# A change to a kernel

A Trainium2 kernel in raw Bass. Each change is traced through the code before it is run; then its result is given, and at the end why.

## The inputs

From the reference program:

~~~python
kernel_name = 'mk_decoder_postln_d2_seqx_r8_3e023a'
~~~

The reference program's inputs, by name, type and shape:

~~~text
x: float32 [4, 512, 128]
ctx_1024: float32 [4, 77, 128]
L0_attn_ln_gamma: float32 [128]
L0_attn_ln_beta: float32 [128]
L0_attn_Wq: float32 [128, 1024]
L0_attn_Wk: float32 [128, 1024]
L0_attn_Wv: float32 [128, 1024]
L0_attn_Wo: float32 [1024, 128]
L0_xattn_Wq: float32 [128, 1024]
L0_xattn_bq: float32 [1024]
L0_xattn_Wk: float32 [128, 1024]
L0_xattn_bk: float32 [1024]
L0_xattn_Wv: float32 [128, 1024]
L0_xattn_bv: float32 [1024]
L0_xattn_Wo: float32 [1024, 128]
L0_xattn_bo: float32 [128]
L0_xattn_ln_gamma: float32 [128]
L0_xattn_ln_beta: float32 [128]
L0_ffn_router_w: float32 [8, 128]
L0_ffn_w1: float32 [8, 512, 128]
L0_ffn_b1: float32 [8, 512]
L0_ffn_w2: float32 [8, 128, 512]
L0_ffn_b2: float32 [8, 128]
L1_attn_Wq: float32 [128, 1024]
L1_attn_Wk: float32 [128, 1024]
L1_attn_Wv: float32 [128, 1024]
L1_attn_Wg: float32 [128, 1024]
L1_attn_Wa: float32 [128, 16]
L1_attn_ba: float32 [16]
L1_attn_Wo: float32 [1024, 128]
L1_attn_gn_w: float32 [1024]
L1_attn_gn_b: float32 [1024]
L1_xattn_Wq: float32 [128, 512]
L1_xattn_Wk: float32 [128, 512]
L1_xattn_Wv: float32 [128, 512]
L1_xattn_Wo: float32 [512, 128]
L1_xattn_bo: float32 [128]
L1_ffn_Wr: float32 [128, 8]
L1_ffn_br: float32 [8]
L1_ffn_W1: float32 [8, 128, 256]
L1_ffn_b1: float32 [8, 256]
L1_ffn_W2: float32 [8, 256, 128]
L1_ffn_b2: float32 [8, 128]
~~~

## The kernel

This version passes the check below. Parts that the changes do not touch are left out, as marked.

~~~python
from contextlib import ExitStack
import concourse.bass as bass
from concourse import mybir
P = 128
ALU = mybir.AluOpType
ACT = mybir.ActivationFunctionType
AX = mybir.AxisListType.X
F32 = mybir.dt.float32
BF16 = mybir.dt.bfloat16
U32 = mybir.dt.uint32
F32R = mybir.dt.float32r
NB = 4
S = 512
NT = S // P
D = 128
DH = 64
C = 77
H = 16
NPAIR = H // 2
HX1 = 8
E = 8
FT0 = 4
FT1 = 2
EPS = 1e-5
UNITS = H * NT
PB, PC, PD, PE_, PF = 4, 8, 12, 16, 20
WORKS = 24
WORK = 27296
PW = H * C + P - C + 1
COLS = {}
# ... lines 31 to 35 left out
NCOLS = _n
ROWS = {"xg": (0, 128), "xb": (128, 256), "ba": (256, 272), "br": (272, 280)}
NROWS = 280
CONSTS = {"ident": (0, 128), "upto": (128, 256), "after": (256, 384), "block": (384, 512), "iota": (512, 520),
          "sel": (520, 536), "mask": (536, 1048), "heads": (1048, 1050)}
NCONSTS = 1050
def decoder(nc, T):
    with ExitStack() as ctx:
        def sb(name, shape, dt=F32):
            return ctx.enter_context(nc.sbuf_tensor(name, shape, dt))
        sems = {}
        def sem(name):
            if name not in sems:
                sems[name] = ctx.enter_context(nc.semaphore(name))
            return sems[name]
        bank = [ctx.enter_context(nc.psum_tensor(f"bank{i}", [P, S], F32)) for i in range(8)]
        x_all = sb("x_all", [P, NB * NT, D])
        xT_all = sb("xT_all", [P, NB, S])
        yT = sb("yT", [P, S])
        res = sb("res", [P, NT, D])
        OT = sb("OT", [P, NPAIR, S])
        W0 = sb("W0", [P, 8192])
# ... lines 58 to 72 left out
        with nc.sbuf_tensor("split", [P, 12 * S], F32R) as split:
            pass
        work = sb("work", [P, WORK])
        HALF = (slice(0, DH), slice(DH, P))
        def col(name, i=0):
            return cols[:, COLS[name][0] + i:COLS[name][0] + i + 1]
        ident = cst[:, 0:128]
        upto = cst[:, 128:256]
        after = cst[:, 256:384]
        block = cst[:, 384:512]
        iota = cst[:, 512:520]
        def carve(at, n, count=1):
            return [work[:, at + i * n:at + (i + 1) * n] for i in range(count)], at + n * count
        (xn,), a = carve(12 * S, S)
        xnT = [W1[:, 4096 + i * S:4096 + (i + 1) * S] for i in range(2)]
        q1A, q2A, k1A = ([split[:, (4 * i + j) * S:(4 * i + j + 1) * S] for j in range(4)] for i in range(3))
# ... lines 89 to 130 left out
        spl_m = sb("spl_m", [16, S], BF16)
        def v3(ap, n):
            return ap.rearrange("p (n k) -> p n k", n=n)
        wqA, wkA, wvA, woA = (W0[:, i * 1024:(i + 1) * 1024] for i in range(4))
        wqB, wkB, wvB, woB = (W1[:, i * 1024:(i + 1) * 1024] for i in range(4))
        w1C, w2C = W0[:, 0:4096], W0[:, 4096:8192]
        wqD, wkD, wvD, wgD, woD = (W1[:, i * 1024:(i + 1) * 1024] for i in range(5))
        wqE, wkE, wvE, woE = (W0[:, i * 512:(i + 1) * 512] for i in range(4))
        w1F, w2F = W1[:, 0:2048], W1[:, 2048:4096]
        ctxT = sb("ctxT", [P, NB * C])
        def out_w(ph):
            return {0: woA, 1: woB, 3: woD, 4: woE}[ph]
        def o_slot(w, p):
            if w // NB == 3:
                s = (8 * (w % NB) + p) % 12
                return OT[:, s, :] if s < 8 else oxD[s - 8]
            return OT[:, p, :]
        CROSS = {1: dict(n="B", w0=PB, np=NPAIR, wq=wqB, wk=wkB, wv=wvB, bias=True),
                 4: dict(n="E", w0=PE_, np=HX1 // 2, wq=wqE, wk=wkE, wv=wvE, bias=False)}
        MOE = {2: dict(n="C", w0=PC, ft=FT0, w1=w1C, w2=w2C, b1="b1_0", r=0, func=ACT.Gelu),
               5: dict(n="F", w0=PF, ft=FT1, w1=w1F, w2=w2F, b1="b1_1", r=1, func=ACT.Relu)}
        TAIL = {0: (10, 15, 16, 16, 22), 1: (1, 3, 4, 5, 8), 2: (3, 5, 6, 8, 11), 3: (4, 5, 6, 6, 7),
                4: (1, 3, 4, 5, 8), 5: (3, 5, 6, 8, 11)}
        def cross_tail(tail, w0, u):
            for b in range(NB - 1):
                k = u - 4 * b - 6
                if 0 <= k < 4:
                    for s in range(2 * k, 2 * k + 2):
                        tail(w0 + b, s)
        def tail_steps(w):
            if w // NB in (1, 4) and w % NB < NB - 1:
                return (0, 2, 4, 5, 6)
            return (0, 1, 2, 2, 3) if w == PD - 1 else TAIL[min((w + 1) // NB, 5)]
        def out_pieces(w):
            return 4 if w < NB - 1 else 1
        y_ready, yT_ready, yt_ready = sem("y_ready"), sem("yT_ready"), sem("yt_ready")
        x_ready, xTp_ready, xT_ready = sem("x_ready"), sem("xTp_ready"), sem("xT_ready")
        dve_chain, act_chain, pool_chain = sem("dve_chain"), sem("act_chain"), sem("pool_chain")
        dma_in = {k: sem("dma_" + k) for k in ("x", "small", "A", "B", "C", "D", "E", "F", "out")}
        consts_ready = sem("consts_ready")
        def loaded(eng, what, n=1):
            eng.wait_ge(dma_in[what], 16 * n)
        DMA_COUNT = {"x": 4, "small": 7, "A": 4, "B": 5, "C": 2, "D": 5, "E": 4, "F": 2}
        ENDS = {0: [("a_pv", 32), ("a_o", 32)],
# ... lines 175 to 178 left out
        def enter(eng, ph):
            for name, value in ENDS[ph - 1]:
                eng.wait_ge(sem(name), value)
        owner = {}
        where = {}
        def take(pe, i, reader, value):
            if i in owner:
                s, n = owner[i]
                pe.wait_ge(s, n)
            owner[i] = (reader, value)
            return bank[i]
        turn = [0]
        def take_next(pe, key, reader, value):
            i = 6 + turn[0] % 2
            turn[0] += 1
            where[key] = bank[i]
            return take(pe, i, reader, value)
        block_ctx = ctx.enter_context(nc.Block())
        @block_ctx.sync
        def _(sp):
            sp.dma_start(x_all[:, 0:4, :], T["x"][0].rearrange("(t p) d -> p t d", p=P)).then_inc(dma_in["x"], 16)
            sp.dma_start(cst[:, 0:520], T["consts"][:, 0:520]).then_inc(dma_in["small"], 16)
            sp.dma_start(work[:, 26000:26530], T["consts"][:, 520:1050]).then_inc(dma_in["small"], 16)
# ... lines 202 to 204 left out
            for b in range(1, NB):
                sp.dma_start(x_all[:, 4 * b:4 * b + 4, :], T["x"][b].rearrange("(t p) d -> p t d", p=P))\
                    .then_inc(dma_in["x"], 16)
            sp.dma_start(v3(woA, 8), T["L0_attn_Wo"].rearrange("(n p) d -> p n d", p=P)).then_inc(dma_in["A"], 16)
# ... lines 209 to 233 left out
            for b in range(NB):
                sp.wait_ge(x_ready, PF + b + 1)
                sp.dma_start(T["out"][b].rearrange("(t p) d -> p t d", p=P), x_all[:, 4 * b:4 * b + 4, :])\
                    .then_inc(dma_in["out"], 16)
            sp.wait_ge(dma_in["out"], 16 * NB)
        @block_ctx.tensor
        def _(pe):
            mm = nc.tensor.matmul
            def tail(w, s, last=False):
                ph = w // NB
                at = tail_steps(w)
                k, pieces = s - at[0], out_pieces(w)
                if 0 <= k < pieces and ph in (0, 1, 3, 4):
                    n = 4 if ph == 4 else 8
                    if k == 0:
                        pe.wait_ge(sem({0: "a_o", 1: "B_o", 3: "d_og", 4: "E_o"}[ph]), n * (w % NB + 1))
                        take_next(pe, ("y", w), yT_ready, w + 1)
                    for p in range(k * n // pieces, (k + 1) * n // pieces):
                        m = mm(where["y", w][:, :], out_w(ph)[:, p * P:(p + 1) * P], o_slot(w, p),
                               start=(p == 0), stop=(p == n - 1))
                    if k == pieces - 1:
                        m.then_inc(y_ready, 1)
                if s == at[1]:
                    pe.wait_ge(yT_ready, w + 1)
                    out = take_next(pe, ("yt", w), sem("sum_done"), w + 1)
                    for t in range(NT):
                        m = nc.tensor.transpose(out[:, t * P:(t + 1) * P], yT[:, t * P:(t + 1) * P], ident)
                    m.then_inc(yt_ready, 1)
                if s == at[4] and w < PF:
                    pe.wait_ge(x_ready, w + 1)
                    out = take_next(pe, ("xT", w), xT_ready, w + 1)
                    b = w % NB
                    for t in range(NT):
                        m = nc.tensor.transpose(out[:, t * P:(t + 1) * P], x_all[:, 4 * b + t, :], ident)
                    m.then_inc(xTp_ready, 1)
            def a_norm_T(b):
                pe.wait_ge(sem("a_xn"), b + 1)
                out = take_next(pe, ("a_xn", b), sem("a_xnT"), b + 1)
                for t in range(NT):
                    m = nc.tensor.transpose(out[:, t * P:(t + 1) * P], v3(xn, NT)[:, t, :], ident)
                m.then_inc(sem("a_xnp"), 1)
            def a_v(b, hf, t):
                n = 8 * b + 4 * hf + t
                pe.wait_ge(sem("a_xnT"), b + 1)
                out = take_next(pe, ("a_v", n), sem("a_vs"), n + 1)
                mm(out[:, :], xnT[b % 2][:, t * P:(t + 1) * P], wvA[:, hf * S:(hf + 1) * S], start=True, stop=True)\
                    .then_inc(sem("a_vp"), 1)
            def a_qk(g, w, ready, done):
                b, p = g // 8, g % 8
                pe.wait_ge(sem("a_xnT"), b + 1)
                out = take_next(pe, (ready, g), sem(done), g + 1)
                mm(out[:, :], w[:, p * P:(p + 1) * P], xnT[b % 2], start=True, stop=True).then_inc(sem(ready), 1)
            def a_scores(u):
                g, hh, t = u // 8, (u // 4) % 2, u % 4
                if u % 8 == 0:
                    pe.wait_ge(sem("a_qs"), g + 1)
                    pe.wait_ge(sem("a_qd"), g + 1)
                    pe.wait_ge(sem("a_ks"), g + 1)
                out = take(pe, u % 3, sem("a_e"), u + 1)
                i = 2 * (g % 2) + hh
                k = k1A[i]
                mm(out[:, :], q1A[i][:, t * P:(t + 1) * P], k, start=True, stop=False)
                mm(out[:, :], q2A[i][:, t * P:(t + 1) * P], k, start=False, stop=True).then_inc(sem("a_s"), 1)
            def a_turn(u):
                pe.wait_ge(sem("a_n"), u + 1)
                out = take(pe, 3 + u % 2, sem("a_pt"), u + 1)
                for k in range(NT):
                    m = nc.tensor.transpose(out[:, k * P:(k + 1) * P], pA[u % 5][:, k * P:(k + 1) * P], ident)
                m.then_inc(sem("a_t"), 1)
            def a_out(g, k):
                b, p = g // 8, g % 8
                if k == 0:
                    pe.wait_ge(sem("a_pt"), 8 * g + 8)
                    pe.wait_ge(sem("a_vs"), 8 * b + 4 * (p // 4) + 4)
                    take(pe, 5, sem("a_o"), g + 1)
                for hh in range(2):
                    m = mm(bank[5][hh * DH:(hh + 1) * DH, :], v3(vA[p // 4], NT)[:, k, (2 * (p % 4) + hh) * DH:(2 * (p % 4) + hh + 1) * DH],
                           v3(ptA[(2 * g + hh) % 4], NT)[:, k, :], start=(k == 0), stop=(k == NT - 1))
                if k == NT - 1:
                    m.then_inc(sem("a_pv"), 1)
            loaded(pe, "small", 7)
            loaded(pe, "A", 4)
            a_norm_T(0)
            a_qk(0, wkA, "a_kp", "a_ke")
            a_qk(0, wqA, "a_qp", "a_qe")
            for t in range(NT):
                a_v(0, 0, t)
            NU = NB * UNITS
            for u in range(NU + 9):
                b, s, g, j = u // UNITS, u % UNITS, u // 8, u % 8
                if u < NU:
                    if b:
                        tail(b - 1, s)
                    if s == 24 and b + 1 < NB:
                        a_norm_T(b + 1)
                    if j == 0 and g + 1 < 32:
                        a_qk(g + 1, wkA, "a_kp", "a_ke")
                    if j == 1 and g + 1 < 32:
                        a_qk(g + 1, wqA, "a_qp", "a_qe")
                    if 48 <= s < 56 and s % 2 and b + 1 < NB:
                        a_v(b + 1, 0, (s - 48) // 2)
                    if 16 <= s < 24 and s % 2:
                        a_v(b, 1, (s - 16) // 2)
                    a_scores(u)
                if 4 <= u < NU + 4:
                    a_turn(u - 4)
                if u >= 13:
                    h, k = divmod(u - 13, 8)
                    if k < NT and h < 32:
                        a_out(h, k)
            def cross_kv(c):
                n = c["n"]
                for p in range(c["np"]):
                    out = take_next(pe, (n + "k", p), sem(n + "_ks"), p + 1)
                    mm(out[:, 0:NB * C], c["wk"][:, p * P:(p + 1) * P], ctxT[:, :], start=True, stop=True)\
                        .then_inc(sem(n + "_kp"), 1)
                nh = c["np"] * P // S
                for i in range(NB * nh):
                    b, hf = i // nh, i % nh
                    out = take_next(pe, (n + "v", i), sem(n + "_vs"), i + 1)
                    mm(out[0:C, :], ctxT[:, b * C:(b + 1) * C], c["wv"][:, hf * S:(hf + 1) * S], start=True, stop=True)\
                        .then_inc(sem(n + "_vp"), 1)
            def cross_q(c, b):
                n, np_ = c["n"], c["np"]
                pe.wait_ge(xT_ready, c["w0"] - NB + b + 1)
                for p in range(np_):
                    k = np_ * b + p
                    out = take_next(pe, (n + "q", k), sem(n + "_qs"), k + 1)
                    mm(out[:, :], c["wq"][:, p * P:(p + 1) * P], xT_all[:, b, :], start=True, stop=True)\
                        .then_inc(sem(n + "_qp"), 1)
            def cross_scores(c, b, t):
# ... lines 365 to 370 left out
                for p in range(np_):
# ... lines 372 to 374 left out
                    m = mm(out[:, (p % 3) * 2 * C:(p % 3 + 1) * 2 * C],
                           v3(qTB, NPAIR)[:, p, t * P:(t + 1) * P], kd, start=True, stop=True)
                m.then_inc(sem(n + "_s"), 1)
            def cross_turn(c, b, t):
                n, np_ = c["n"], c["np"]
                u = NT * b + t
                nq = np_ * 2 // 4
                pe.wait_ge(sem(n + "_n"), u + 1)
                for q in range(nq):
                    k = nq * u + q
                    out = take(pe, 3 + k % 2, sem(n + "_pt"), k + 1)
                    for i in range(4):
                        h = 4 * q + i
                        m = nc.tensor.transpose(out[:, i * P:(i + 1) * P], pB[u % 3][:, h * C:h * C + P], ident)
                    m.then_inc(sem(n + "_t"), 1)
            def cross_out(c, b):
# ... lines 391 to 395 left out
                for p in range(np_):
                    k = np_ * b + p
                    out = take_next(pe, (n + "o", k), sem(n + "_o"), k + 1)
                    for hh in range(2):
                        h = 2 * p + hh
                        m = mm(out[hh * DH:(hh + 1) * DH, :], v3(vcB, NB)[:, b, h * DH:(h + 1) * DH],
                               v3(ptB, H)[:, h, :], start=True, stop=True)
                    m.then_inc(sem(n + "_pv"), 1)
            def cross(ph):
# ... lines 405 to 425 left out
            def moe_logits(m_, b):
                n, r = m_["n"], m_["r"]
                pe.wait_ge(xT_ready, m_["w0"] - NB + b + 1)
                out = take_next(pe, (n + "lg", b), sem(n + "_lg"), b + 1)
                for t in range(NT):
                    m = mm(out[:, t * E:(t + 1) * E], xT_all[:, b, t * P:(t + 1) * P], rw[:, r * E:(r + 1) * E],
                           start=True, stop=True)
                m.then_inc(sem(n + "_lgp"), 1)
            def moe_wT(m_, b):
                n = m_["n"]
                pe.wait_ge(sem(n + "_wt"), b + 1)
                out = take_next(pe, (n + "wT", b), sem(n + "_sel"), b + 1)
                for t in range(NT):
                    m = nc.tensor.transpose(out[0:E, t * P:(t + 1) * P], rt[:, 11, t, :], ident)
                m.then_inc(sem(n + "_wTp"), 1)
            def moe_h(m_, i):
                n, steps = m_["n"], E * m_["ft"]
                b, s = i // steps, i % steps
                pe.wait_ge(xT_ready, m_["w0"] - NB + b + 1)
                out = take(pe, i % 3, sem(n + "_h"), i + 1)
                mm(out[:, :], m_["w1"][:, s * P:(s + 1) * P], xT_all[:, b, :], start=True, stop=True)\
                    .then_inc(sem(n + "_hp"), 1)
# ... lines 448 to 452 left out
                def contract(i):
                    b, k = i // steps, i % steps
                    if k == 0:
                        take(pe, 5, yT_ready, m_["w0"] + b + 1)
                        mm(bank[5][:, :], b2[:, r, :], wT_C[0:E, (b % 2) * S:(b % 2 + 1) * S], start=True, stop=False)
                    pe.wait_ge(sem(n + "_hw"), i + 1)
                    m = mm(bank[5][:, :], m_["w2"][:, k * D:(k + 1) * D], hwC[i % 3], start=False, stop=(k == steps - 1))
                    if k == steps - 1:
                        m.then_inc(y_ready, 1)
                    else:
                        m.then_inc(sem(n + "_c"), 1)
# ... lines 464 to 486 left out
            def d_alpha(b):
                pe.wait_ge(xT_ready, PC + b + 1)
                out = take_next(pe, ("d_al", b), sem("d_z"), b + 1)
                for t in range(NT):
                    m = mm(out[:, t * H:(t + 1) * H], xT_all[:, b, t * P:(t + 1) * P], rw[:, 16:32], start=True, stop=True)
                m.then_inc(sem("d_al"), 1)
            def d_sums(b):
                pe.wait_ge(sem("d_sp"), b + 1)
                out = take_next(pe, ("d_LT", b), sem("d_lsel"), b + 1)
                for t in range(NT):
                    m = mm(out[0:H, t * P:(t + 1) * P], v3(spD[3], NT)[:, t, :], upto, start=True, stop=True)
                m.then_inc(sem("d_LT"), 1)
                out = take_next(pe, ("d_lc", b), sem("d_lcs"), b + 1)
                mm(out[:, 0:64], upto, spD[3], start=True, stop=True)
                mm(out[:, 64:128], after, spD[3], start=True, stop=True).then_inc(sem("d_lcp"), 1)
            def d_v(b, hf, t):
                n = 8 * b + 4 * hf + t
                out = take_next(pe, ("d_v", n), sem("d_vs"), n + 1)
                mm(out[:, :], xT_all[:, b, t * P:(t + 1) * P], wvD[:, hf * S:(hf + 1) * S], start=True, stop=True)\
                    .then_inc(sem("d_vp"), 1)
            def d_decays(g):
# ... lines 508 to 515 left out
                for hh in range(2):
                    out = take(pe, 1 - hh, sem("d_dm"), 2 * g + hh + 1)
                    mm(out[:, :], sel[:, 2 * p + hh:2 * p + hh + 1].to_broadcast([P, P]), lsel_b[b % 2],
                       start=True, stop=False)
                    mm(out[:, :], ident_b[:, :], mask[:, :], start=False, stop=True).then_inc(sem("d_la"), 1)
            def d_proj(g, i):
                b, p = g // 8, g % 8
                pe.wait_ge(xT_ready, PC + b + 1)
                reader = (sem("d_silu"), 2 * g + i + 1) if i < 2 else (sem("d_th"), g + 1)
                out = take_next(pe, ("d_p", g, i), *reader)
                mm(out[:, :], (wqD, wkD, wgD)[i][:, p * P:(p + 1) * P], xT_all[:, b, :], start=True, stop=True)\
                    .then_inc(sem("d_gp_" if i == 2 else "d_pp"), 1)
            def d_scores(g):
                pe.wait_ge(sem("d_qb"), g + 1)
                for c2 in range(2):
                    out = take(pe, 2 + c2, sem("d_at"), 2 * g + c2 + 1)
                    for c in (2 * c2, 2 * c2 + 1):
                        m = mm(out[:, (c % 2) * 256:(c % 2 + 1) * 256], kTD[g % 2][:, c * P:(c + 1) * P],
                               qbD[g % 2][:, c * 256:(c + 1) * 256], start=True, stop=True)
                    m.then_inc(sem("d_s"), 1)
            def d_kturn(g):
                pe.wait_ge(sem("d_silu"), 2 * g + 2)
                out = take(pe, 4, sem("d_kd"), g + 1)
                for c in range(NT):
                    m = nc.tensor.transpose(out[:, c * P:(c + 1) * P], kTD[g % 2][:, c * P:(c + 1) * P], ident)
                m.then_inc(sem("d_kt"), 1)
            def d_state(g):
                b, p = g // 8, g % 8
                pe.wait_ge(sem("d_kd"), g + 1)
                pe.wait_ge(sem("d_vs"), 8 * b + 4 * (p // 4) + 4)
                out = take(pe, 4, sem("d_st"), g + 1)
                for c in range(NT - 1):
                    m = mm(out[:, c * P:(c + 1) * P], kdD[g % 2][:, c * P:(c + 1) * P],
                           v3(vD[p // 4], NT)[:, c, (p % 4) * P:(p % 4 + 1) * P], start=True, stop=True)
                m.then_inc(sem("d_dl"), 1)
# ... lines 551 to 566 left out
            def d_mean(k, i):
                pe.wait_ge(sem("d_gs"), 2 * k + i + 1)
                out = take_next(pe, ("d_gn", 2 * k + i), sem("d_gr"), 2 * k + i + 1)
                src = gnD[0][:, 4 * (k % 2):4 * (k % 2) + 4] if i == 0 else gnD[2][:, 0:4]
                mm(out[:, 0:4], block, src, start=True, stop=True).then_inc(sem("d_gp"), 1)
            def phase_d():
                loaded(pe, "D", DMA_COUNT["D"])
# ... lines 574 to 621 left out
        def _(act):
            A = nc.scalar.activation
            chain = [0]
            def link(ins):
                chain[0] += 1
                ins.then_inc(act_chain, 1)
                act.wait_ge(act_chain, chain[0])
            def tail(w, s):
                ph, b = w // NB, w % NB
                at = tail_steps(w)
                if s == at[0] + out_pieces(w) - 1:
                    act.wait_ge(y_ready, w + 1)
                    if w:
                        act.wait_ge(yt_ready, w)
                    src = bank[5] if ph in (2, 5) else where["y", w]
                    if ph in (1, 4):
                        A(yT[:, :], src[:, :], ACT.Identity, bias=col("bo0" if ph == 1 else "bo1")).then_inc(yT_ready, 1)
                    else:
                        A(yT[:, :], src[:, :], ACT.Copy).then_inc(yT_ready, 1)
                if s == at[4] and w < PF:
                    act.wait_ge(xTp_ready, w + 1)
                    A(xT_all[:, b, :], where["xT", w][:, :], ACT.Copy).then_inc(xT_ready, 1)
            def a_norm_T(b):
                act.wait_ge(sem("a_xnp"), b + 1)
                if b >= 2:
                    act.wait_ge(sem("a_kp"), 8 * (b - 1))
                    act.wait_ge(sem("a_vp"), 8 * (b - 1))
                A(xnT[b % 2], where["a_xn", b][:, :], ACT.Identity, bias=col("ln_b"), scale=col("ln_g"))\
                    .then_inc(sem("a_xnT"), 1)
            def a_v(b, hf, t):
                n = 8 * b + 4 * hf + t
                act.wait_ge(sem("a_vp"), n + 1)
                if b and t == 0:
                    act.wait_ge(sem("a_pv"), 8 * b - 8 + 4 * hf + 4)
                A(v3(vA[hf], NT)[:, t, :], where["a_v", n][:, :], ACT.Copy).then_inc(sem("a_vs"), 1)
            def a_evac(g, proj, dst, free, done, scale):
                act.wait_ge(sem(proj), g + 1)
                if g:
                    act.wait_ge(sem(free), g)
                A(dst, where[proj, g][:, :], ACT.Copy, scale=scale).then_inc(sem(done), 1)
            def a_k(g):
                a_evac(g, "a_kp", ktA, "a_ks", "a_ke", 1.0)
            def a_q(g):
                if g:
                    act.wait_ge(sem("a_qd"), g)
                a_evac(g, "a_qp", qtA, "a_qs", "a_qe", 0.125)
            def a_qdup(g, hh):
                act.wait_ge(sem("a_qe"), g + 1)
                if g >= 2:
                    act.wait_ge(sem("a_s"), 8 * (g - 1))
                m = A(q2A[2 * (g % 2) + hh][HALF[1 - hh], :], qtA[HALF[hh], :], ACT.Copy)
                if hh:
                    m.then_inc(sem("a_qd"), 1)
            def a_exp(u):
                act.wait_ge(sem("a_mx"), u + 1)
                if u >= 5:
                    act.wait_ge(sem("a_t"), u - 4)
                A(pA[u % 5], bank[u % 3][:, :], ACT.Exp, bias=nmax[:, u % 8:u % 8 + 1],
                  accum_out=rsum[0][:, u % 8:u % 8 + 1]).then_inc(sem("a_e"), 1)
            def a_pt(u):
                h = u // 4
                act.wait_ge(sem("a_t"), u + 1)
                if u >= 16 and u % 8 == 0:
                    act.wait_ge(sem("a_pv"), u // 8 - 1)
                A(v3(ptA[h % 4], NT)[:, :, (u % 4) * P:(u % 4 + 1) * P], v3(bank[3 + u % 2][:, :], NT), ACT.Copy)\
                    .then_inc(sem("a_pt"), 1)
            loaded(act, "small", 7)
            a_norm_T(0)
            a_k(0)
            a_q(0)
            a_qdup(0, 0)
            a_qdup(0, 1)
            for t in range(NT):
                a_v(0, 0, t)
            NU = NB * UNITS
            for u in range(NU + 4):
                b, s, g, j = u // UNITS, u % UNITS, u // 8, u % 8
                if u < NU:
                    if b:
                        tail(b - 1, s)
                    if s == 24 and b + 1 < NB:
                        a_norm_T(b + 1)
                    if 48 <= s < 56 and s % 2 and b + 1 < NB:
                        a_v(b + 1, 0, (s - 48) // 2)
                    if 16 <= s < 24 and s % 2:
                        a_v(b, 1, (s - 16) // 2)
                    a_exp(u)
                    if g + 1 < 32:
                        if j == 0:
                            a_k(g + 1)
                        if j == 1:
                            a_q(g + 1)
                        if j in (3, 4):
                            a_qdup(g + 1, j - 3)
                if u >= 4:
                    a_pt(u - 4)
            def cross_v(c):
                n = c["n"]
                nh = c["np"] * P // S
                act.wait_ge(sem(n + "_zero"), 2)
                for i in range(NB * nh):
                    act.wait_ge(sem(n + "_vp"), i + 1)
                    b, hf = i // nh, i % nh
                    A(v3(vcB, NB)[0:C, b, hf * S:(hf + 1) * S], where[n + "v", i][0:C, :], ACT.Copy)\
                        .then_inc(sem(n + "_vs"), 1)
            def cross_q(c, b):
# ... lines 728 to 730 left out
                for p in range(np_):
                    k = np_ * b + p
                    act.wait_ge(sem(n + "_qp"), k + 1)
                    src = where[n + "q", k][:, :]
                    if c["bias"]:
                        i = A(v3(qTB, NPAIR)[:, p, :], src, ACT.Identity, bias=col("bq", p))
                    else:
                        i = A(v3(qTB, NPAIR)[:, p, :], src, ACT.Copy)
                    i.then_inc(sem(n + "_qs"), 1)
            def cross_exp(c, b, t):
                n = c["n"]
                u = NT * b + t
                hs = 2 * c["np"]
                act.wait_ge(sem(n + "_sub"), u + 1)
                p = pB[u % 3][:, 0:hs * C]
                A(p, p, ACT.Exp, scale=0.125).then_inc(sem(n + "_e"), 1)
            def cross_pt(c, b, t):
                n = c["n"]
                nq = c["np"] * 2 // 4
                u = NT * b + t
                if t == 0 and b:
                    act.wait_ge(sem(n + "_pv"), c["np"] * b)
                for q in range(nq):
                    k = nq * u + q
                    act.wait_ge(sem(n + "_t"), k + 1)
                    A(v3(ptB, H)[:, 4 * q:4 * q + 4, t * P:(t + 1) * P], v3(bank[3 + k % 2][:, :], NT), ACT.Copy)\
                        .then_inc(sem(n + "_pt"), 1)
# ... lines 758 to 778 left out
            def moe_exp(m_, b):
                n = m_["n"]
                act.wait_ge(sem(n + "_d"), b + 1)
                if n == "C":
                    A(lnv[:, 4, :], lnv[:, 3, :], ACT.Exp).then_inc(sem(n + "_e"), 1)
                else:
                    A(rt[:, 2, :, :], rt[:, 1, :, :], ACT.Exp).then_inc(sem(n + "_e"), 1)
# ... lines 786 to 800 left out
            def d_softplus(b):
                act.wait_ge(sem("d_az"), b + 1)
                link(A(spD[2], spD[1], ACT.Exp, scale=-1.0))
                A(spD[2], spD[2], ACT.Ln, bias=1.0).then_inc(sem("d_ln"), 1)
            def d_kdec(b):
                act.wait_ge(sem("d_lcs"), b + 1)
                if b >= 2:
                    act.wait_ge(sem("d_kd"), 8 * (b - 1))
                A(kdecD[b % 2], lcD[b % 2][:, 64:128], ACT.Exp, scale=-1.0).then_inc(sem("d_kdec"), 1)
            def d_v(b, hf, t):
                n = 8 * b + 4 * hf + t
                act.wait_ge(sem("d_vp"), n + 1)
                if b and t == 0:
                    act.wait_ge(sem("d_pv"), 8 * b - 8 + 4 * hf + 4)
                A(v3(vD[hf], NT)[:, t, :], where["d_v", n][:, :], ACT.Copy).then_inc(sem("d_vs"), 1)
# ... lines 816 to 833 left out
            def d_tanh(g, i):
                src = where["d_p", g, i][:, :]
                if i < 2:
                    act.wait_ge(sem("d_pp"), 2 * g + i + 1)
                    if g:
                        act.wait_ge(sem("d_silu"), 2 * g - 1 + i)
                    A(tqD[i], src, ACT.Tanh, scale=0.5).then_inc(sem("d_tq"), 1)
                else:
                    act.wait_ge(sem("d_gp_"), g + 1)
                    if g >= 8:
                        act.wait_ge(sem("d_og"), g - 7)
                    A(thD[g % 8], src, ACT.Tanh, scale=0.5).then_inc(sem("d_th"), 1)
            def d_o(g):
                act.wait_ge(sem("d_pv"), g + 1)
                act.wait_ge(sem("d_bs"), g + 1)
                if g >= 12:
                    act.wait_ge(y_ready, PD + (g - 12) // 8 + 1)
                elif g == 0:
                    act.wait_ge(y_ready, PB + 4)
                A(o_slot(PD + g // 8, g % 8), bank[5][:, :], ACT.Copy).then_inc(sem("d_o"), 1)
# ... lines 854 to 890 left out
            for s in range(32):
                tail(WORKS - 1, s)
        @block_ctx.vector
        def _(dve):
            V = nc.vector
            chain = [0]
            def link(ins):
                chain[0] += 1
                ins.then_inc(dve_chain, 1)
                dve.wait_ge(dve_chain, chain[0])
            def ln_stats(src):
                for t in range(NT):
                    i = V.bn_stats(bn[:, t, :], src[:, t, :])
                link(i)
                for t in range(NT):
                    i = V.bn_aggr(mv[:, t, :], bn[:, t, :])
                link(i)
                link(V.tensor_scalar(lnv[:, 0, :], mv[:, :, 1], EPS, None, ALU.add))
            def rsqrt(var, tmp, y):
                link(V.tensor_scalar(tmp.bitcast(U32), var.bitcast(U32), 1, None, ALU.logical_shift_right))
                link(V.tensor_scalar(y.bitcast(U32), tmp.bitcast(U32), -1.0, 1597463007.0, ALU.mult, ALU.add))
                for _ in range(4):
                    link(V.tensor_tensor(tmp, y, y, ALU.mult))
                    link(V.scalar_tensor_tensor(out=tmp, in0=tmp, scalar=-0.5, in1=var, op0=ALU.mult, op1=ALU.mult))
                    link(V.scalar_tensor_tensor(out=y, in0=tmp, scalar=1.5, in1=y, op0=ALU.add, op1=ALU.mult))
            def ln_apply(src, dst):
                rsqrt(lnv[:, 0, :], lnv[:, 2, :], lnv[:, 1, :])
                for t in range(NT):
                    i = V.tensor_scalar(dst[:, t, :], src[:, t, :], mv[:, t, 0:1], lnv[:, 1, t:t + 1],
                                        ALU.subtract, ALU.mult)
                return i
            def tail(w, s):
                ph, b = w // NB, w % NB
                at = tail_steps(w)
                x = x_all[:, 4 * b:4 * b + 4, :]
                if s == at[1]:
                    dve.wait_ge(yt_ready, w + 1)
                    V.tensor_tensor(res[:, :, :], x, v3(where["yt", w][:, :], NT), ALU.add).then_inc(sem("sum_done"), 1)
                    dve.wait_ge(sem("sum_done"), w + 1)
                    ln_stats(res)
                if ph == 1:
                    if s == at[2]:
                        link(ln_apply(res, res))
                        g, bb = (rows[:, ROWS[k][0]:ROWS[k][1]].unsqueeze(1).to_broadcast([P, NT, D]) for k in ("xg", "xb"))
                        link(V.tensor_tensor(res[:, :, :], res[:, :, :], g, ALU.mult))
                        link(V.tensor_tensor(res[:, :, :], res[:, :, :], bb, ALU.add))
                        link(V.tensor_tensor(res[:, :, :], res[:, :, :], x, ALU.add))
                        ln_stats(res)
                    if s == at[3]:
                        ln_apply(res, x).then_inc(x_ready, 1)
                elif s == at[2]:
                    ln_apply(res, x).then_inc(x_ready, 1)
            def split_rows(src, n, dst):
                link(V.tensor_copy(dst[0:n, :], src))
                link(V.tensor_tensor(spl_r[0:n, :], src, dst[0:n, :], ALU.subtract))
                link(V.tensor_copy(spl_m[0:n, :], spl_r[0:n, :]))
                V.tensor_copy(dst[32:32 + n, :], spl_m[0:n, :])
                return V.tensor_tensor(dst[64:64 + n, :], spl_r[0:n, :], spl_m[0:n, :], ALU.subtract)
            def a_split(g, step):
                for hh in range(2):
                    i, own, other = 2 * (g % 2) + hh, HALF[hh], HALF[1 - hh]
                    if step == 1:
                        if hh == 0:
                            dve.wait_ge(sem("a_ke"), g + 1)
                            if g >= 2:
                                dve.wait_ge(sem("a_s"), 8 * (g - 1))
                        m = V.tensor_copy(k1A[i][own, :], ktA[own, :])
                    if step == 2:
                        m = V.tensor_tensor(k1A[i][other, :], ktA[own, :], k1A[i][own, :].bitcast(F32), ALU.subtract)
                    if step == 3:
                        if hh == 0:
                            dve.wait_ge(sem("a_qe"), g + 1)
                        m = V.tensor_copy(q1A[i][own, :], qtA[own, :])
                    if step == 4 + hh:
                        m = V.tensor_tensor(q2A[i][own, :], qtA[own, :], q1A[i][own, :].bitcast(F32), ALU.subtract)
                    if step == 6:
                        m = V.tensor_copy(q1A[i][other, :], q2A[i][own, :].bitcast(F32))
                if step == 2:
                    m.then_inc(sem("a_ks"), 1)
                elif step == 6:
                    m.then_inc(sem("a_qs"), 1)
                elif step != 4:
                    link(m)
            def a_max(u):
                dve.wait_ge(sem("a_s"), u + 1)
                if u >= 8:
                    dve.wait_ge(sem("a_e"), u - 7)
                V.tensor_reduce(nmax[:, u % 8:u % 8 + 1], bank[u % 3][:, :], AX, ALU.max, negate=True)\
                    .then_inc(sem("a_mx"), 1)
            def a_norm(u):
                r = slice(u % 8, u % 8 + 1)
                dve.wait_ge(sem("a_e"), u + 1)
                if u >= 8:
                    dve.wait_ge(sem("a_n"), u - 7)
                V.reciprocal(rsum[1][:, r], rsum[0][:, r]).then_inc(sem("a_r"), 1)
            def a_o(g):
                b = g // 8
                dve.wait_ge(sem("a_pv"), g + 1)
                if b and g % 8 == 0:
                    dve.wait_ge(y_ready, b)
                V.tensor_copy(OT[:, g % 8, :], bank[5][:, :]).then_inc(sem("a_o"), 1)
            loaded(dve, "small", 7)
            V.tensor_copy(ident_b[:, :], ident)
            V.tensor_copy(sel[:, :], work[:, 26000:26016])
            V.tensor_copy(heads[:, :], work[:, 26528:26530])
            V.tensor_copy(mask[:, :], work[:, 26016:26528]).then_inc(consts_ready, 1)
            loaded(dve, "x", 4)
            ln_stats(x_all[:, 0:4, :])
            ln_apply(x_all[:, 0:4, :], v3(xn, NT)).then_inc(sem("a_xn"), 1)
            for step in range(1, 7):
                a_split(0, step)
            NU = NB * UNITS
            for u in range(NU + 1):
                b, s, g, j = u // UNITS, u % UNITS, u // 8, u % 8
                if u < NU:
                    if b:
                        tail(b - 1, s)
                    if b + 1 < NB and s == 22:
                        ln_stats(x_all[:, 4 * b + 4:4 * b + 8, :])
                    if b + 1 < NB and s == 23:
                        dve.wait_ge(sem("a_xnp"), b + 1)
                        ln_apply(x_all[:, 4 * b + 4:4 * b + 8, :], v3(xn, NT)).then_inc(sem("a_xn"), 1)
                    a_max(u)
                if 1 <= u < NU + 1:
                    a_norm(u - 1)
                if 1 <= j <= 6 and g + 1 < 32:
                    a_split(g + 1, j)
                if j == 1 and g >= 2:
                    a_o(g - 2)
            a_o(30)
            a_o(31)
            def cross_k(c):
                n = c["n"]
                dve.wait_ge(sem(n + "_zero"), 1)
                kd = kdB.rearrange("p (q b h c) -> p q b h c", q=NPAIR, b=NB, h=2)
                for p in range(c["np"]):
                    dve.wait_ge(sem(n + "_kp"), p + 1)
                    src = where[n + "k", p]
                    for hh in range(2):
                        r = slice(hh * DH, (hh + 1) * DH)
                        s_ = src[r, 0:NB * C].rearrange("p (b c) -> p b c", b=NB)
                        if c["bias"]:
                            i = V.tensor_scalar(kd[r, p, :, hh, :], s_, col("bk", p)[r, :], None, ALU.add)
                        else:
                            i = V.tensor_copy(kd[r, p, :, hh, :], s_)
                    i.then_inc(sem(n + "_ks"), 1)
            def cross_sub(c, b, t):
                n, np_ = c["n"], c["np"]
                u = NT * b + t
                dve.wait_ge(sem(n + "_s"), u + 1)
# ... lines 1041 to 1051 left out
            def cross_norm(c, b, t):
                n, hs = c["n"], 2 * c["np"]
                u = NT * b + t
                dve.wait_ge(sem(n + "_e"), u + 1)
                p = v3(pB[u % 3][:, 0:hs * C], hs)
                if u < 3:
                    dve.wait_ge(sem(n + "_zero"), 3)
                link(V.tensor_reduce(statB[2][:, 0:hs], p, AX, ALU.add))
                link(V.reciprocal(statB[3][:, 0:hs], statB[2][:, 0:hs]))
                V.tensor_tensor(p, p, statB[3][:, 0:hs].unsqueeze(2).to_broadcast([P, hs, C]), ALU.mult)\
                    .then_inc(sem(n + "_n"), 1)
            def cross_o(c, b):
# ... lines 1064 to 1066 left out
                for p in range(np_):
                    k = np_ * b + p
                    dve.wait_ge(sem(n + "_pv"), k + 1)
                    src = where[n + "o", k][:, :]
                    if c["bias"]:
                        i = V.tensor_scalar(OT[:, p, :], src, col("bv", p), None, ALU.add)
                    else:
                        i = V.tensor_copy(OT[:, p, :], src)
                    i.then_inc(sem(n + "_o"), 1)
            def cross(ph):
# ... lines 1077 to 1094 left out
            def bc(ap):
                return ap.to_broadcast([P, 4, 8])
            def moe_route1(m_, b):
                n = m_["n"]
                dve.wait_ge(sem(n + "_lgp"), b + 1)
                lg = rt[:, 0, :, :]
                src = v3(where[n + "lg", b][:, 0:4 * E], 4)
                if n == "C":
                    V.tensor_copy(lg, src).then_inc(sem(n + "_lg"), 1)
                    dve.wait_ge(sem(n + "_lg"), b + 1)
                    for t in range(NT):
# ... lines 1106 to 1112 left out
                else:
                    br = rows[:, ROWS["br"][0]:ROWS["br"][1]].unsqueeze(1).to_broadcast([P, 4, 8])
                    V.tensor_tensor(lg, src, br, ALU.add).then_inc(sem(n + "_lg"), 1)
                    dve.wait_ge(sem(n + "_lg"), b + 1)
                    link(V.tensor_reduce(rt[:, 3, :, 0], lg, AX, ALU.max))
# ... lines 1118 to 1147 left out
            def moe_route3(m_, b):
                n = m_["n"]
                dve.wait_ge(sem(n + "_wTp"), b + 1)
                src = where[n + "wT", b][0:E, :]
                V.tensor_copy(wT_C[0:E, (b % 2) * S:(b % 2 + 1) * S], src)
                if n == "C":
                    dve.wait_ge(sem("C_zero"), 1)
                split_rows(src, E, wsel_b[b % 2]).then_inc(sem(n + "_sel"), 1)
            def moe(ph):
                m_ = MOE[ph]
# ... lines 1158 to 1182 left out
            def d_z(b):
                dve.wait_ge(sem("d_al"), b + 1)
                ba = rows[:, ROWS["ba"][0]:ROWS["ba"][1]].unsqueeze(1).to_broadcast([P, NT, H])
                V.tensor_tensor(v3(spD[0], NT), v3(where["d_al", b][:, 0:64], NT), ba, ALU.add).then_inc(sem("d_z"), 1)
                dve.wait_ge(sem("d_z"), b + 1)
                link(V.tensor_scalar(spD[1], spD[0], -1.0, None, ALU.mult))
                V.tensor_tensor(spD[1], spD[1], spD[0], ALU.max).then_inc(sem("d_az"), 1)
            def d_sp(b):
                dve.wait_ge(sem("d_ln"), b + 1)
                V.scalar_tensor_tensor(out=spD[3], in0=spD[0], scalar=0.0, in1=spD[2], op0=ALU.max, op1=ALU.add)\
                    .then_inc(sem("d_sp"), 1)
            def d_lsel(b):
                dve.wait_ge(sem("d_LT"), b + 1)
                split_rows(where["d_LT", b][0:H, :], H, lsel_b[b % 2]).then_inc(sem("d_lsel"), 1)
                dve.wait_ge(sem("d_lcp"), b + 1)
                V.tensor_copy(lcD[b % 2], where["d_lc", b][:, 0:128]).then_inc(sem("d_lcs"), 1)
            def d_silu(g, i):
                dve.wait_ge(sem("d_tq"), 2 * g + i + 1)
                if g >= 2:
                    dve.wait_ge(sem("d_s"), 2 * (g - 1))
                    if i:
                        dve.wait_ge(sem("d_kt"), g - 1)
                    else:
                        dve.wait_ge(sem("d_qe"), g - 1)
                th = tqD[i]
                out = qTD[g % 2] if i == 0 else kTD[g % 2]
                V.scalar_tensor_tensor(out=out, in0=th, scalar=1.0, in1=where["d_p", g, i][:, :],
                                       op0=ALU.add, op1=ALU.mult).then_inc(sem("d_silu"), 1)
            def d_kd(g):
                b, p = g // 8, g % 8
                dve.wait_ge(sem("d_kt"), g + 1)
                dve.wait_ge(sem("d_kdec"), b + 1)
                if g >= 2:
                    dve.wait_ge(sem("d_dl"), g - 1)
                kdec = v3(kdecD[b % 2], NT)[:, :, 2 * p:2 * p + 2].unsqueeze(3).to_broadcast([P, NT, 2, DH])
                V.tensor_tensor(kdD[g % 2].rearrange("p (c h d) -> p c h d", c=NT, h=2),
                                bank[4][:, :].rearrange("p (c h d) -> p c h d", c=NT, h=2), kdec, ALU.mult)\
                    .then_inc(sem("d_kd"), 1)
            def d_at(g):
                dve.wait_ge(sem("d_dm"), 2 * g + 2)
                if g >= 3:
                    dve.wait_ge(sem("d_pv"), g - 2)
                for c2 in range(2):
                    dve.wait_ge(sem("d_s"), 2 * g + c2 + 1)
                    r = slice(c2 * S, (c2 + 1) * S)
                    V.scalar_tensor_tensor(out=atD[g % 3][:, r], in0=bank[2 + c2][:, :], scalar=0.25, in1=dmD[g % 2][:, r],
                                           op0=ALU.mult, op1=ALU.mult).then_inc(sem("d_at"), 1)
# ... lines 1230 to 1259 left out
            def d_spread(k):
                dve.wait_ge(sem("d_gp"), 2 * k + 1)
                dve.wait_ge(sem("d_gs"), 2 * k + 1)
                V.tensor_copy(gnD[7][:, 0:4], where["d_gn", 2 * k][:, 0:4]).then_inc(sem("d_gr"), 1)
                dve.wait_ge(sem("d_gr"), 2 * k + 1)
                r = slice(4 * (k % 2), 4 * (k % 2) + 4)
                link(V.tensor_tensor(gnD[2][:, 0:4], gnD[0][:, r], gnD[7][:, 0:4], ALU.subtract))
                link(V.tensor_tensor(gnD[2][:, 0:4], gnD[2][:, 0:4], gnD[2][:, 0:4], ALU.mult))
                V.tensor_tensor(gnD[2][:, 0:4], gnD[2][:, 0:4], gnD[1][:, r], ALU.add).then_inc(sem("d_gs"), 1)
            def d_gate(k):
# ... lines 1270 to 1276 left out
                A_, B_ = gnD[6][:, 12:16], gnD[5][:, 8:12]
# ... lines 1278 to 1329 left out
        def _(pool):
            G = nc.gpsimd
            chain = [0]
            def link(ins):
                chain[0] += 1
                ins.then_inc(pool_chain, 1)
                pool.wait_ge(pool_chain, chain[0])
# ... lines 1337 to 1382 left out
def kernel(**inputs):
# ... lines 1384 to 1386 left out
    I = {k: np.asarray(v) for k, v in inputs.items()}
    def by_partition(v, n):
        return v.reshape(n, P).T
# ... lines 1390 to 1412 left out
    c[:, 536:1048] = np.tile((i[:, None] > i[None, :]) * 1e30, (1, NT))
# ... lines 1414 to 1416 left out
    T = {}
    feed = {}
    for k, a in arrays.items():
        a = np.ascontiguousarray(a)
        feed[f"in_{k}"] = a
        T[k] = nc.dram_tensor(f"in_{k}", a.shape, mybir.dt.from_np(a.dtype), kind="ExternalInput").ap()
    T["out"] = nc.dram_tensor("out_0", (NB, S, D), F32, kind="ExternalOutput").ap()
# ... lines 1424 to 1427 left out
~~~

## The check

Each version is built for the chip and then run in the instruction-level simulator with its race detector on. The run must end, and the outputs must be finite and agree with the reference within bounds. A version can fail by a data race, a semaphore race, a deadlock, NaN or inf, wrong values, a read of memory that it has not written, or a refusal by the build. The simulator fills memory that was never written with NaN and refuses most reads of bytes that still belong to an earlier tile.

## Change 1, to the kernel above

~~~diff
--- before.py
+++ after.py
@@ -149,7 +149,7 @@
                  4: dict(n="E", w0=PE_, np=HX1 // 2, wq=wqE, wk=wkE, wv=wvE, bias=False)}
         MOE = {2: dict(n="C", w0=PC, ft=FT0, w1=w1C, w2=w2C, b1="b1_0", r=0, func=ACT.Gelu),
                5: dict(n="F", w0=PF, ft=FT1, w1=w1F, w2=w2F, b1="b1_1", r=1, func=ACT.Relu)}
-        TAIL = {0: (10, 15, 16, 16, 22), 1: (1, 3, 4, 5, 8), 2: (3, 5, 6, 8, 11), 3: (4, 5, 6, 6, 7),
+        TAIL = {0: (10, 14, 17, 17, 22), 1: (1, 3, 4, 5, 8), 2: (3, 5, 6, 8, 11), 3: (4, 5, 6, 6, 7),
                 4: (1, 3, 4, 5, 8), 5: (3, 5, 6, 8, 11)}
         def cross_tail(tail, w0, u):
             for b in range(NB - 1):
@@ -324,7 +324,7 @@
                 if u < NU:
                     if b:
                         tail(b - 1, s)
-                    if s == 24 and b + 1 < NB:
+                    if s == 26 and b + 1 < NB:
                         a_norm_T(b + 1)
                     if j == 0 and g + 1 < 32:
                         a_qk(g + 1, wkA, "a_kp", "a_ke")
@@ -699,7 +699,7 @@
                 if u < NU:
                     if b:
                         tail(b - 1, s)
-                    if s == 24 and b + 1 < NB:
+                    if s == 26 and b + 1 < NB:
                         a_norm_T(b + 1)
                     if 48 <= s < 56 and s % 2 and b + 1 < NB:
                         a_v(b + 1, 0, (s - 48) // 2)
@@ -909,12 +909,15 @@
             def rsqrt(var, tmp, y):
                 link(V.tensor_scalar(tmp.bitcast(U32), var.bitcast(U32), 1, None, ALU.logical_shift_right))
                 link(V.tensor_scalar(y.bitcast(U32), tmp.bitcast(U32), -1.0, 1597463007.0, ALU.mult, ALU.add))
-                for _ in range(4):
+                for _ in range(3):
                     link(V.tensor_tensor(tmp, y, y, ALU.mult))
                     link(V.scalar_tensor_tensor(out=tmp, in0=tmp, scalar=-0.5, in1=var, op0=ALU.mult, op1=ALU.mult))
                     link(V.scalar_tensor_tensor(out=y, in0=tmp, scalar=1.5, in1=y, op0=ALU.add, op1=ALU.mult))
-            def ln_apply(src, dst):
+            def ln_rstd():
                 rsqrt(lnv[:, 0, :], lnv[:, 2, :], lnv[:, 1, :])
+            def ln_apply(src, dst, rstd=True):
+                if rstd:
+                    ln_rstd()
                 for t in range(NT):
                     i = V.tensor_scalar(dst[:, t, :], src[:, t, :], mv[:, t, 0:1], lnv[:, 1, t:t + 1],
                                         ALU.subtract, ALU.mult)
@@ -926,9 +929,18 @@
                 if s == at[1]:
                     dve.wait_ge(yt_ready, w + 1)
                     V.tensor_tensor(res[:, :, :], x, v3(where["yt", w][:, :], NT), ALU.add).then_inc(sem("sum_done"), 1)
-                    dve.wait_ge(sem("sum_done"), w + 1)
-                    ln_stats(res)
-                if ph == 1:
+                    if w >= NB - 1:
+                        dve.wait_ge(sem("sum_done"), w + 1)
+                        ln_stats(res)
+                if w < NB - 1:
+                    if s == at[1] + 1:
+                        dve.wait_ge(sem("sum_done"), w + 1)
+                        ln_stats(res)
+                    if s == at[1] + 2:
+                        ln_rstd()
+                    if s == at[2]:
+                        ln_apply(res, x, rstd=False).then_inc(x_ready, 1)
+                elif ph == 1:
                     if s == at[2]:
                         link(ln_apply(res, res))
                         g, bb = (rows[:, ROWS[k][0]:ROWS[k][1]].unsqueeze(1).to_broadcast([P, NT, D]) for k in ("xg", "xb"))
@@ -1002,21 +1014,24 @@
             NU = NB * UNITS
             for u in range(NU + 1):
                 b, s, g, j = u // UNITS, u % UNITS, u // 8, u % 8
+                if u >= 1:
+                    a_norm(u - 1)
+                if u < NU:
+                    a_max(u)
+                if j == 0 and g >= 2:
+                    a_o(g - 2)
+                if 1 <= j <= 6 and g + 1 < 32:
+                    a_split(g + 1, j)
                 if u < NU:
                     if b:
                         tail(b - 1, s)
                     if b + 1 < NB and s == 22:
                         ln_stats(x_all[:, 4 * b + 4:4 * b + 8, :])
                     if b + 1 < NB and s == 23:
+                        ln_rstd()
+                    if b + 1 < NB and s == 24:
                         dve.wait_ge(sem("a_xnp"), b + 1)
-                        ln_apply(x_all[:, 4 * b + 4:4 * b + 8, :], v3(xn, NT)).then_inc(sem("a_xn"), 1)
-                    a_max(u)
-                if 1 <= u < NU + 1:
-                    a_norm(u - 1)
-                if 1 <= j <= 6 and g + 1 < 32:
-                    a_split(g + 1, j)
-                if j == 1 and g >= 2:
-                    a_o(g - 2)
+                        ln_apply(x_all[:, 4 * b + 4:4 * b + 8, :], v3(xn, NT), rstd=False).then_inc(sem("a_xn"), 1)
             a_o(30)
             a_o(31)
             def cross_k(c):
~~~

### Trace

1. The hunks, in order.
 - `TAIL[0]` becomes `(10, 14, 17, 17, 22)`. It sets the steps of the phase-0 tail on PE, ACT and DVE (banks 6/7, `yT`, `res`, `x_all`).
 - PE `a_norm_T(b + 1)` moves from s = 24 to s = 26 (banks 6/7, `a_xn`, `a_xnp`).
 - ACT `a_norm_T(b + 1)` moves the same way (`xnT`, `a_xnT`).
 - `rsqrt` runs 3 Newton rounds instead of 4, and `ln_rstd` is split out of `ln_apply` (`lnv`).
 - DVE `tail` for w < 3 is spread over steps 14, 15, 16 and 17 (`res`, `bn`, `mv`, `lnv`, `sum_done`, `x_ready`).
 - The DVE phase-A loop is reordered to `a_norm(u - 1)`, `a_max(u)`, `a_o` at j == 0, `a_split`, then the tail and LN steps. `a_o` touches bank 5, `OT`, `a_pv` and `a_o`.

2. Steps of the tail. `tail_steps(w)` gives `TAIL[0]` for w = 0, 1, 2 and `TAIL[1]` for w = 3, because (3+1)//4 = 1.
 - With four pieces, PE runs the output matmuls at s = 10..13 and increments `y_ready` at 13.
 - ACT reads them at `at[0] + out_pieces(w) - 1` = 13 and increments `yT_ready`.
 - PE transposes at 14 after `pe.wait_ge(yT_ready, w + 1)`.
 Could PE wait at 14 for something behind it? ACT's step 13 needs only PE's step 13 and `yt_ready` of the previous w, so no.

3. Banks 6/7. After the yt take at s = 14, the next takes are k at 16 and q at 17. The take at 17 gets yt's bank and waits `sum_done` w+1, which DVE issues in iteration 14. Around the moved call the takes are xT at 22, a_v at 23, k at 24, q at 25 and a_xn at 26. PE's code makes the `owner` entries in this same order, so the readers stay consistent. The first use of the new `xnT` is a_v at s = 49, and that waits `a_xnT` for b+2. The move closes.

4. LN state across the split. For w < 3:
 - s = 14: the sum into `res`.
 - s = 15: `dve.wait_ge(sem("sum_done"), w + 1)`, then `ln_stats`.
 - s = 16: `ln_rstd`.
 - s = 17: the apply.
 Does another user of `mv` or `lnv` come between? The next batch's `ln_stats` is at 22, its rstd at 23 and its apply at 24, so none does. Each step that produces `mv` or `lnv` ends in `link(...)`, which waits for its own increment. That is one of the cures the Trainium skill's VectorE page names for a same-engine read after write. `xn` is overwritten at 24 only after `dve.wait_ge(sem("a_xnp"), b + 1)`. For w = 3 the `w >= NB - 1` branch keeps the sum and statistics together, and the old apply branch `elif s == at[2]` still runs.

5. Three Newton rounds. The seed's error of about 3.4e-2 becomes about 1.7e-3, then about 5e-6, then below fp32 rounding. Accuracy holds.

6. Order of `a_norm` and `a_max`. `a_norm(u - 1)` now precedes `a_max(u)` and waits `a_e >= u`, which is exp(u-1). That exp needs `a_mx >= u`, issued one DVE iteration earlier. ACT work before it, such as tail step 13 or `a_norm_T` at 26, needs PE steps of no later iteration and DVE work of earlier iterations (`a_xn` at 24). Neither of these closes a cycle. At j = 1, `a_split` step 1 needs `a_ke` from ACT's j = 0, behind exp(8g), whose max has been done.

7. `a_o` at j == 0. In iteration u = 8g DVE waits `a_pv >= g - 1`, from a_out(g-2, 3). Since `divmod(u - 13, 8)` gives (g-2, 3) at u = 8g, PE issues it in that same iteration, behind a_turn(8g-4). That turn needs `a_n` for 8g-4, whose reciprocal DVE issued in iteration 8g-3, and a_pt(8g-6), behind exp(8g-2). Both precede DVE's wait. The Pool code is left out, but its input is available. The check for OT reuse, `y_ready >= b` at s = 16, is met by PE's s = 13. PE's read of `OT` at s = 10 waits `a_o >= 8(w+1)`, reached at DVE s = 8.

8. Trips of `a_o`. The loop is `for u in range(NU + 1)` with NU = 4·64 = 256.
 - First: u = 16, g = 2, a_o(0).
 - Middle: u = 128, g = 16, a_o(14).
 - u = 248, g = 31, a_o(29).
 - Last: u = 256, so j = 0 and g = 32. The condition `if j == 0 and g >= 2:` sits outside `if u < NU`, so a_o(30) runs.
 After the loop the code still has `a_o(30)` and `a_o(31)`. Before the change the condition was j == 1, and u = 256 has j = 0, so the loop stopped at a_o(29). Now a_o(30) runs twice and DVE makes 33 increments of `a_o`.

9. Is the second a_o(30) harmless? The first waits `a_pv >= 31`, copies bank 5 to `OT[:, 6, :]` and raises `a_o` to 31. PE's `take(pe, 5, sem("a_o"), g + 1)` for group 31 waits for the owner's value, 31, so the first copy alone releases it. PE also waits `a_pt >= 256`, which comes from ACT and does not depend on the second copy, and `a_vs`. PE's matmuls of a_out(31, 0) into bank 5 are therefore not ordered after the second copy's read of bank 5. That is an unordered PE write and DVE read of one PSUM bank; the Trainium skill's PSUM page says that such access must be semaphore-guarded by bank. The copy may well finish early in time, but no wait enforces it.

10. What follows from the extra count? The second copy raises `a_o` to 32 before a_o(31) has run. The w = 3 tail on PE waits `n * (w % NB + 1)` = 32 on `a_o`, and the printed part of `ENDS[0]` also has `("a_o", 32)`. Both are met one copy early. PE's matmul with `o_slot(3, 7)` = `OT[:, 7, :]` then lacks an edge to a_o(31)'s write of that slot, unless an unseen line of `cross` adds one. This is a second unordered pair, on SBUF, and it could also give a stale head pair. All these increments come from DVE in one order, so the fault shows as unordered memory access rather than as a contest between incrementers.

11. Weighing. The tail split, the moved transposes and the shorter Newton loop all close. The extra a_o(30) at u = 256 is certain in the built program. The edge it lacks, between its read of bank 5 and group 31's writes, is met before any output is compared. No wait hangs, because the counts are only too high. The forecast is a data race on bank 5, with the early read of `OT` slot 7 close behind. Wrong values would be the later symptom.

Verdict before the run: it fails with a data race (chance of passing: 4 in 100).

### Result

The version failed with a data race.

~~~text
RaceCondition: Single-core race (core 0)
WRITE(OT) without proper synchronization with prior op WRITE(OT) which is DVE instruction #1038, but this WRITE is only synchronized with DVE instructions through #1036.
Prior Instruction I-13960 : DVE TensorCopy wait:S[a_pv]>=31 out=[dt.float32@OT_set+3072:[[4096, 128], [1, 512]]] in=[dt.float32@bank5_set:[[512, 128], [1, 512]]]  update:S[a_o]++1
Current Instruction I-13962 : DVE TensorCopy wait:S[a_pv]>=31 out=[dt.float32@OT_set+3072:[[4096, 128], [1, 512]]] in=[dt.float32@bank5_set:[[512, 128], [1, 512]]]  update:S[a_o]++1
~~~

## Trying a fix

Step 8 found it: both a_o(30) calls appear as I-13960 and I-13962, each waiting a_pv>=31 and writing OT+3072, slot 6 (6·512). DVE synchronization reaches #1036, short of the first copy, #1038. The loop's call belongs to the change; the call after it is surplus.

~~~diff
--- before.py
+++ after.py
@@ -1033,5 +1033,4 @@
                         dve.wait_ge(sem("a_xnp"), b + 1)
                         ln_apply(x_all[:, 4 * b + 4:4 * b + 8, :], v3(xn, NT), rstd=False).then_inc(sem("a_xn"), 1)
-            a_o(30)
             a_o(31)
             def cross_k(c):
~~~

With the call gone, the loop drains groups 0 to 30 and a_o(31) follows, so a_o totals 32 and each group's count again marks its own copy. The wait a_pv>=31 at u = 256 is met by a_out(30, 3), which PE issues at u = 256 without needing that copy. The risk left is another fault in the reordered tail or moved transposes that this early message hid; the printed waits there close. Chance of passing: 90 in 100.

The patched version passed the check.

The run confirms that one a_o(30) suffices: the patched version passes the check, and was not run on a chip. The patch cures the fault by removing the surplus copy and adds no wait. It gives up nothing of the change, since the reordered loop keeps its `a_o` at j == 0. No other printed place needs the same mend. The other hunks passed together; none was tested alone.

## Why change 1 failed

The deciding rule is the message's: a DVE write needs synchronization with an earlier DVE write to the same bytes, even though both are on one engine. In the first kernel `a_o` ran at j == 1, so the trailing trip u = 256 ran none; the loop ended with a_o(29) at u = 249, and the two written-out calls finished the count.

A chip could be harmed too (not run). The extra increment brings `a_o` to 32 before a_o(31), so PE's wait for 32 in the w = 3 tail no longer covers slot 7, unless a line left out adds an edge. The second copy may also read bank 5 while group 31's matmuls write it, which the Trainium skill's PSUM page calls a collision.

The trace in hindsight. Step 8 decided it, with its trip count. Step 11 is false on the pair: "The forecast is a data race on bank 5". The check stopped at two DVE writes of `OT`. Step 9 asked whether the second copy is harmless but tested only bank 5, so it missed that write after write. The bank 5 hazard of step 9 follows from the printed waits. The slot 7 hazard of step 10 rests on left-out lines of `cross`: if `cross_kv` runs before that tail on PE, its later takes wait for `B_ks`, which DVE raises only after a_o(31). The result does not show either hazard, and the patched version has neither, since a_o(30) runs once. The patched version also keeps the tail split, the moved transposes and three Newton rounds, so its pass agrees with steps 3 to 5.

To carry over. When a call inside a loop with an extra trailing trip moves to another residue of the index, run that last trip by hand and compare it with the calls written out after the loop; a duplicated copy both rewrites its slot and puts the semaphore one count ahead.
